# Pre-norm graph convolution with normalised adjacency, batch norm, leaky ReLU, residual

A Trainium2 kernel in raw Bass, and a series of changes to it. Each change is traced through the code, then its result is given.

`make_schedule` builds one list of steps over the 16 x 16 grid of 512 x 512 adjacency tiles, and every compute engine walks that list with its own queue. Row sums of row g give `deg`; the gpsimd queue then runs `scale_group(g)` at the use of tile (g, g), multiplying the rows of `y` in place by `dinv`, so any other tile in column c may be used only after the use of (c, c). Tiles below the diagonal are summed and used on arrival, the next three above it wait in `keep`, and the rest are loaded again later through the five-slot `ring`. Each use is transposed into `tp`, split into `hi` and `lo`, and multiplied by `ysplit` into one of two `acc` banks, where chains of uses follow one another through `evacuated`. Closed chains are folded into `z`, scaled, transposed and put through batch norm, leaky ReLU and the residual add, all ordered by counting semaphores.

## The reference

~~~python
import numpy as np
import jax
import jax.numpy as jnp
def _softmax(x, axis=-1):
    return jax.nn.softmax(x, axis=axis)
def _gelu(x):
    return jax.nn.gelu(x, approximate=True)
def _silu(x):
    return jax.nn.silu(x)
def _sigmoid(x):
    return jax.nn.sigmoid(x)
def _layernorm(x, axis=-1, eps=1e-05):
    m = jnp.mean(x, axis=axis, keepdims=True)
    v = jnp.var(x, axis=axis, keepdims=True)
    return (x - m) / jnp.sqrt(v + eps)
def _scatter_add(tgt, idx, src, axis=0):
    return tgt.at[idx].add(src)
def _segment_sum(src, seg, n):
    return jax.ops.segment_sum(src, seg, n)
kernel_name = 'mk_adj_preln_d1_adj_r2_1d6a3f'
def setup_inputs(seed: int=0):
    np.random.seed(seed)
    _w = jnp.asarray
    def _rec_inputs():
        import jax
        import jax.numpy as jnp
        _gk = jax.random.key(seed)
        x = 0.0002141 + 1 * jax.random.normal(jax.random.fold_in(_gk, 1), (8192, 64), jnp.float32)
        _a = jax.random.bernoulli(jax.random.fold_in(_gk, 2), 0.000976562, (8192, 8192))
        _a = jnp.logical_or(_a, jnp.eye(8192, dtype=bool))
        _af = _a.astype(jnp.float32)
        _af = _af * jax.random.uniform(jax.random.fold_in(_gk, 3), (8192, 8192), jnp.float32, 0.05, 1)
        adj = _af
        return (x, adj)
    x, adj = _rec_inputs()
    def _L0_gnn_setup():
        import jax, jax.numpy as jnp
        import numpy as np
        N = 6144
        D_IN = 64
        D_OUT = 64
        BN_EPS = 1e-05
        LEAKY_SLOPE = 0.01
        def _normalize_adj(A):
            n = A.shape[0]
            idx = jnp.arange(n)
            A = A.at[idx, idx].add(1.0)
            d = jax.lax.rsqrt(A.sum(axis=1))
            return d[:, None] * A * d[None, :]
        key = jax.random.key(seed)
        k_h, k_w, k_b, k_a = jax.random.split(key, 4)
        H = jax.random.normal(k_h, (N, D_IN), dtype=jnp.float32)
        W = jax.random.normal(k_w, (D_IN, D_OUT), dtype=jnp.float32) * (1.0 / np.sqrt(D_IN))
        b = jax.random.normal(k_b, (D_OUT,), dtype=jnp.float32) * 0.01
        gamma = jnp.ones((D_OUT,), dtype=jnp.float32)
        beta = jnp.zeros((D_OUT,), dtype=jnp.float32)
        A = jax.random.uniform(k_a, (N, N), dtype=jnp.float32)
        return {'H': H, 'W': W, 'b': b, 'gamma': gamma, 'beta': beta, 'A': A}
    _L0_gnn_all = _L0_gnn_setup()
    _L0_gnn_in = {k: v for k, v in _L0_gnn_all.items() if k in ('W', 'b', 'gamma', 'beta')}
    del _L0_gnn_all
    return {'x': x, 'adj': adj, 'L0_gnn_W': _L0_gnn_in['W'], 'L0_gnn_b': _L0_gnn_in['b'], 'L0_gnn_gamma': _L0_gnn_in['gamma'], 'L0_gnn_beta': _L0_gnn_in['beta']}
def reference(x, adj, L0_gnn_W, L0_gnn_b, L0_gnn_gamma, L0_gnn_beta):
    import jax
    import jax.numpy as jnp
    def _L0_gnn_ref(H, W, b, gamma, beta, A):
        import jax, jax.numpy as jnp
        import numpy as np
        N = 6144
        D_IN = 64
        D_OUT = 64
        BN_EPS = 1e-05
        LEAKY_SLOPE = 0.01
        def _normalize_adj(A):
            n = A.shape[0]
            idx = jnp.arange(n)
            A = A.at[idx, idx].add(1.0)
            d = jax.lax.rsqrt(A.sum(axis=1))
            return d[:, None] * A * d[None, :]
        A_hat = _normalize_adj(A)
        X = H @ W + b
        out = A_hat @ X
        mean = out.mean(axis=0)
        var = out.var(axis=0)
        out = (out - mean) * jax.lax.rsqrt(var + BN_EPS) * gamma + beta
        return jax.nn.leaky_relu(out, negative_slope=LEAKY_SLOPE)
    h = jnp.maximum(_layernorm(x, axis=-1), 0.0)
    x = x + _L0_gnn_ref(h, L0_gnn_W, L0_gnn_b, L0_gnn_gamma, L0_gnn_beta, adj)
    return x
_drawn_inputs = setup_inputs
def setup_inputs(seed=0):
    import zlib
    import numpy as np
    out = dict(_drawn_inputs(seed))
    spreads = {'L0_gnn_gamma': (1.0, 0.2), 'L0_gnn_beta': (0.0, 0.1)}
    factors = {'L0_gnn_b': 22.399}
    for name, (base, spread) in spreads.items():
        noise = np.random.default_rng([zlib.crc32(name.encode()), seed]).standard_normal(out[name].shape)
        drawn = base * np.exp(spread * noise) if base else spread * noise
        out[name] = jnp.asarray(drawn.astype(out[name].dtype))
    for name, factor in factors.items():
        out[name] = (out[name] * factor).astype(out[name].dtype)
    return out
~~~

## The kernel

This version passes the check below.

~~~python
from contextlib import ExitStack
import concourse.bass as bass
from concourse import mybir
P = 128
N = 8192
F = 64
TS = 512
G = N // TS
RB = TS // P
RING = 5
DEPTH = 5
LAG = DEPTH - 1
BAND = 3
N_KEEP = (BAND + 1) * BAND
EARLY = {8: (0, 1), 9: (2, 3)}
EARLY_TO = 8
LAST_ROWS = (0, 12, 1, 13, 2, 14, 3, 4, 5, 6, 7, 8, 9, 10, 11)
CH = 8
CB = N // P // CH
LN_EPS = 1e-5
BN_EPS = 1e-5
SLOPE = 0.01
def make_schedule():
    steps, uses, loads, chains = [], [], [], []
    count = dict(ring=0, v=0, a=0)
    arrived = {}
    kept = {}
    busy = dict(v=0.0, a=0.0)
    def load(g, c, again=False):
        if c == g:
            place = ("diag", 0)
        elif not again and 0 < c - g <= BAND:
            place = ("keep", (g % (BAND + 1)) * BAND + c - g - 1)
        else:
            place = ("ring", count["ring"] % RING)
            count["ring"] += 1
        arrived[place] = arrived.get(place, 0) + 1
        loads.append(dict(g=g, c=c, place=place, nth=arrived[place], sum=None, use=None))
        if place[0] != "ring":
            kept[(g, c)] = loads[-1]
        return loads[-1]
    def new_chain(acc):
        chains.append(dict(acc=acc, uses=[]))
        return chains[-1]
    def add_use(ld, chain):
        u = dict(g=ld["g"], c=ld["c"], chain=chain, load=ld, m=len(uses))
        uses.append(u)
        chain["uses"].append(u)
        ld["use"] = u
        busy["v"] += 2.4
        busy["a"] += 1.9
        return u
    def summed(ld):
        for e in busy:
            busy[e] *= 0.9
        by = "v" if ld["c"] == ld["g"] or busy["v"] + 2.2 <= busy["a"] + 2.45 else "a"
        busy[by] += 2.2 if by == "v" else 2.45
        count[by] += 1
        ld["sum"] = (by, count[by])
    row_chain = {}
    for g in range(G):
        row_chain[g] = new_chain(g % 2)
        lower, upper = list(range(g)), list(range(g + 1 + BAND, G)) + list(range(g + 1, min(g + 1 + BAND, G)))
        order = []
        while lower or upper:
            if len(lower) * (G - 1 - g) >= len(upper) * g and lower:
                order.append(lower.pop(0))
            else:
                order.append(upper.pop(0))
        extra = []
        if g >= 1:
            extra.append((g - 1, g - 1, False, row_chain[g - 1]))
        if g >= BAND + 1:
            chain = new_chain((g - 1) % 2)
            r = g - 1 - BAND
            extra += [(r, c, False, chain) for c in range(r + 1, r + 1 + BAND)]
        for r in EARLY.get(g, ()):
            chain = new_chain((g - 1) % 2)
            extra += [(r, c, True, chain) for c in range(r + 1 + BAND, EARLY_TO)]
        first = min(2, g - 1)
        gap = max(1, (G - 1 - BAND - first) // (len(extra) + 1))
        lowers = since = 0
        def do_extra():
            r, c, again, chain = extra.pop(0)
            ld = load(r, c, True) if again else kept[(r, c)]
            steps.append(dict(kind="use", g=r, c=c, load=ld, use=add_use(ld, chain)))
        for c in order:
            started = lowers > first or (lowers == first and c < g)
            if extra and started and (since % gap == 0 or c == g - 1 and extra[0][0:2] == (g - 1, g - 1)):
                do_extra()
            since += started
            while 0 < c - g <= BAND and any(r == g - 1 - BAND for r, *_ in extra):
                do_extra()
            ld = load(g, c)
            u = None
            if c < g:
                u = add_use(ld, row_chain[g])
                lowers += 1
            summed(ld)
            steps.append(dict(kind="tile", g=g, c=c, load=ld, use=u))
        while extra:
            do_extra()
        ld = load(g, g)
        summed(ld)
        steps.append(dict(kind="diag", g=g, c=g, load=ld, use=None, sums_a=count["a"]))
    for step, then in zip(steps, steps[1:] + [None]):
        own = [step["load"]] if step["kind"] == "tile" else []
        step["sums"] = step.get("sums", []) + own
        if own and step["use"] is None and then and then["use"]:
            step["sums"], then["sums"] = [], step["sums"]
    acc = 0
    for n, g in enumerate(LAST_ROWS):
        chain = new_chain(acc)
        acc = 1 - acc
        start = (EARLY_TO if g < EARLY_TO - BAND - 1 else g + 1 + BAND) if g < G - 1 - BAND else g + 1
        for i, c in enumerate(range(start, G)):
            if n == 0 and i == 2:
                ld = kept[(G - 1, G - 1)]
                steps.append(dict(kind="use", g=G - 1, c=G - 1, load=ld, sums=[], use=add_use(ld, row_chain[G - 1])))
            ld = kept[(g, c)] if c - g <= BAND else load(g, c, True)
            steps.append(dict(kind="use", g=g, c=c, load=ld, sums=[], use=add_use(ld, chain)))
    chains.sort(key=lambda ch: ch["uses"][-1]["m"])
    rows = [ch["uses"][0]["g"] for ch in chains]
    finals = 0
    for k, ch in enumerate(chains):
        ch["k"], ch["g"] = k, rows[k]
        ch["opens"] = rows[k] not in rows[:k]
        ch["final"] = finals if rows[k] not in rows[k + 1:] else None
        finals += ch["final"] is not None
        begins = ch["uses"][0]["m"]
        before = [o["k"] for o in chains[:k] if o["acc"] == ch["acc"]]
        assert all(chains[o]["uses"][-1]["m"] < begins for o in before)
        ch["after"] = max(before, default=None)
    assert finals == G and len(uses) == G * G
    return steps, uses, loads, chains
def layer_kernel(nc, x, adj, w, b, gamma, beta, consts, out):
    fp32, fp32r = mybir.dt.float32, mybir.dt.float32r
    ACT, ALU, AX = mybir.ActivationFunctionType, mybir.AluOpType, mybir.AxisListType
    steps, uses, loads, chains = make_schedule()
    close_at = {}
    for ch in chains:
        for stage in range(1, 4):
            close_at.setdefault(ch["uses"][-1]["m"] + stage, []).append((stage, ch))
    n_uses = len(uses)
    adj_t = adj.rearrange("(g r p) (c k) -> g c p r k", p=P, r=RB, k=TS)
    x_t = x.rearrange("(n p) f -> p n f", p=P)
    out_t = out.rearrange("(n p) f -> p n f", p=P)
    NB = N // P
    with ExitStack() as ctx:
        def sb(name, shape, dt=fp32):
            return ctx.enter_context(nc.sbuf_tensor(name, shape, dt))
        def sem(name):
            return ctx.enter_context(nc.semaphore(name))
        ring = sb("ring", [P, RING, RB, TS])
        diag = sb("diag", [P, RB, TS])
        keep = sb("keep", [P, N_KEEP, RB, TS])
        y = sb("y", [P, NB, F])
        z = sb("z", [P, NB * F])
        hi = sb("hi", [P, DEPTH, TS], fp32r)
        lo = sb("lo", [P, DEPTH, TS], fp32r)
        ysplit = sb("ysplit", [P, 2, RB, 2 * F], fp32r)
        closed = sb("closed", [P, TS])
        cst = sb("cst", [P, 2 * P + F])
        ident, half, fold = cst[:, 0:P], cst[:, P:2 * P], cst[:, 2 * P:2 * P + F]
        w2 = sb("w2", [P, 2 * F])
        bias = sb("bias", [P, F])
        gam, bet = sb("gam", [P, 1]), sb("bet", [P, 1])
        junk = sb("junk", [P, 2, TS], mybir.dt.bfloat16)
        rowsum = sb("rowsum", [P, 2, RB, G])
        deg = sb("deg", [P, G, RB])
        dinv = sb("dinv", [P, G, RB])
        power = sb("power", [P, CB])
        mean, var, rstd = sb("mean", [P, CB]), sb("var", [P, CB]), sb("rstd", [P, CB])
        xc = keep[:, N_KEEP - 1, 0].rearrange("p (b f) -> p b f", f=F)
        sq = keep[:, N_KEEP - 1, 1].rearrange("p (b f) -> p b f", f=F)
        stats = sb("stats", [P, G, 6])
        mv = sb("mv", [P, 2])
        fin = sb("fin", [P, 8])
        tail_x = keep[:, 0:2].rearrange("p a r k -> p (a r k)")
        tail_o = keep[:, 2:4].rearrange("p a r k -> p (a r k)")
        h_t = keep[:, N_KEEP - 1, 2]
        tp = [ctx.enter_context(nc.psum_tensor(f"tp{j}", [P, TS], fp32)) for j in range(DEPTH)]
        acc = [ctx.enter_context(nc.psum_tensor(f"acc{j}", [P, TS], fp32)) for j in range(2)]
        m0 = ctx.enter_context(nc.psum_tensor("m0", [P, TS], fp32))
        def tile(place):
            kind, n = place
            return diag[:] if kind == "diag" else (ring if kind == "ring" else keep)[:, n]
        ring_in = [sem(f"ring_in{s}") for s in range(RING)]
        keep_in = [sem(f"keep_in{s}") for s in range(N_KEEP)]
        diag_in = sem("diag_in")
        x_in, small_in, const_in, w_in = sem("x_in"), sem("small_in"), sem("const_in"), sem("w_in")
        w_zero = sem("w_zero")
        sums_v, sums_a = sem("sums_v"), sem("sums_a")
        diag_ready = sem("diag_ready")
        tp_ready, hi_ready, lo_ready = sem("tp_ready"), sem("hi_ready"), sem("lo_ready")
        used = sem("used")
        y_hi, y_lo = sem("y_hi"), sem("y_lo")
        chain_done = sem("chain_done")
        evacuated, folded, combined = sem("evacuated"), sem("folded"), sem("combined")
        scaled, z_tp, z_stat, z_copied = sem("scaled"), sem("z_tp"), sem("z_stat"), sem("z_copied")
        deg_ready, dinv_ready, y_ready = sem("deg_ready"), sem("dinv_ready"), sem("y_ready")
        v_step, p_step = sem("v_step"), sem("p_step")
        power_set = sem("power_set")
        xc_ready, sq_ready, var_ready, rstd_ready = sem("xc_ready"), sem("sq_ready"), sem("var_ready"), sem("rstd_ready")
        h_ready, ht_tp, ht_ready, x_mm, x_ready = sem("h_ready"), sem("ht_tp"), sem("ht_ready"), sem("x_mm"), sem("x_ready")
        xl_in = sem("xl_in")
        mv_ready, mean_mm, q_ready, var_mm, bnv_ready, bnr_ready, ab_ready = (
            sem(n) for n in ("mv_ready", "mean_mm", "q_ready", "var_mm", "bnv_ready", "bnr_ready", "ab_ready"))
        affine, act_done, out_tp, out_ready, out_st = sem("affine"), sem("act_done"), sem("out_tp"), sem("out_ready"), sem("out_st")
        def wait_load(eng, ld):
            kind, n = ld["place"]
            eng.wait_ge(diag_in if kind == "diag" else (ring_in if kind == "ring" else keep_in)[n], 16 * ld["nth"])
        def in_turn(step, by, part_of_use, part_of_sum):
            parts = [(ld, r) for ld in step["sums"] if ld["sum"][0] == by for r in range(RB)]
            slots = RB if step["use"] else 1
            for j in range(slots):
                for ld, r in parts[len(parts) * j // slots:len(parts) * (j + 1) // slots]:
                    part_of_sum(ld, r)
                if step["use"]:
                    part_of_use(step["use"]["m"], j)
        def prologue(n, stage):
            n -= stage
            return n // 4 if 0 <= n < 4 * CH and n % 4 == 0 else None
        block = ctx.enter_context(nc.Block())
        @block.sync
        def _(sp):
            sp.dma_start(z[:], x_t).then_inc(x_in, 16)
            last = {}
            for ld in loads:
                before = last.get(ld["place"])
                if before is not None:
                    if before["sum"]:
                        by, nth = before["sum"]
                        sp.wait_ge(sums_v if by == "v" else sums_a, nth if by == "v" else RB * nth)
                    if before["use"]:
                        sp.wait_ge(tp_ready, RB * (before["use"]["m"] + 1))
                kind, n = ld["place"]
                s = diag_in if kind == "diag" else (ring_in if kind == "ring" else keep_in)[n]
                sp.dma_start(tile(ld["place"]), adj_t[ld["g"], ld["c"]]).then_inc(s, 16)
                last[ld["place"]] = ld
            sp.wait_ge(tp_ready, RB * (1 + max(u["m"] for u in uses if u["load"]["place"][0] == "keep")))
            sp.dma_start(tail_x, x_t).then_inc(xl_in, 16)
            for t in range(CH):
                sp.wait_ge(out_ready, t + 1)
                sp.dma_start(out_t[:, CB * t:CB * (t + 1), :],
                             tail_o[:, CB * F * t:CB * F * (t + 1)]).then_inc(out_st, 16)
            sp.wait_ge(out_st, 16 * CH)
        @block.gpsimd
        def _(pool):
            nc.gpsimd.memset(power[:], -0.5).then_inc(power_set, 1)
            pool.wait_ge(power_set, 1)
            seen_groups = [0]
            def scale_group(g):
                pool.wait_ge(deg_ready, g + 1)
                nc.gpsimd.tensor_tensor(dinv[:, g], deg[:, g], power[:, 0:RB], ALU.pow).then_inc(dinv_ready, 1)
                pool.wait_ge(dinv_ready, g + 1)
                pool.wait_ge(x_ready, g // 2 + 1)
                rows = y[:, RB * g:RB * (g + 1), :]
                nc.gpsimd.tensor_tensor(rows, rows, dinv[:, g].unsqueeze(2).to_broadcast([P, RB, F]),
                                        ALU.mult).then_inc(y_ready, 1)
                pool.wait_ge(y_ready, g + 1)
            for n, step in enumerate(steps):
                u = step["use"]
                if u is not None:
                    m, c = u["m"], u["c"]
                    if c == u["g"]:
                        scale_group(c)
                    if m >= 2:
                        pool.wait_ge(used, RB * (m - 1))
                    rows = y[:, RB * c:RB * (c + 1), :]
                    s = ysplit[:, m % 2]
                    nc.gpsimd.tensor_copy(s[:, :, 0:F], rows).then_inc(y_hi, 1)
                    pool.wait_ge(y_hi, m + 1)
                    nc.gpsimd.tensor_tensor(s[:, :, F:2 * F], rows, s[:, :, 0:F].bitcast(fp32),
                                            ALU.subtract).then_inc(y_lo, 1)
                t = prologue(n, 1)
                if t is not None:
                    pool.wait_ge(var_ready, t + 1)
                    nc.gpsimd.tensor_tensor(rstd[:], var[:], power[:], ALU.pow).then_inc(rstd_ready, 1)
            pool.wait_ge(bnv_ready, 1)
            nc.gpsimd.tensor_tensor(fin[:, 3:4], fin[:, 2:3], power[:, 0:1], ALU.pow).then_inc(bnr_ready, 1)
        @block.tensor
        def _(pe):
            def transposes(u, j):
                v = RB * u["m"] + j
                if j == 0:
                    if u["load"]["place"][0] == "diag":
                        pe.wait_ge(diag_ready, u["g"] + 1)
                    else:
                        wait_load(pe, u["load"])
                if v >= DEPTH:
                    pe.wait_ge(lo_ready, v - DEPTH + 1)
                for r in range(RB):
                    last = nc.tensor.transpose(tp[v % DEPTH][:, P * r:P * (r + 1)],
                                               tile(u["load"]["place"])[:, r, P * j:P * (j + 1)], ident)
                last.then_inc(tp_ready, 1)
            def products(u, j):
                m, ch = u["m"], u["chain"]
                first, last = u is ch["uses"][0], u is ch["uses"][-1]
                bank = acc[ch["acc"]][:]
                v = RB * m + j
                if j == 0:
                    pe.wait_ge(y_lo, m + 1)
                    if first and ch["after"] is not None:
                        pe.wait_ge(evacuated, ch["after"] + 1)
                pe.wait_ge(hi_ready, v + 1)
                nc.tensor.matmul(bank, ysplit[:, m % 2, j, :], hi[:, v % DEPTH, :],
                                 start=first and j == 0, stop=False)
                pe.wait_ge(lo_ready, v + 1)
                nc.tensor.matmul(bank, ysplit[:, m % 2, j, :], lo[:, v % DEPTH, :],
                                 start=False, stop=last and j == RB - 1).then_inc(used, 1)
            def close(stage, ch):
                k, g, f = ch["k"], ch["g"], ch["final"]
                if stage == 2:
                    pe.wait_ge(evacuated, k + 1)
                    if k >= 1:
                        pe.wait_ge(combined, k)
                        if before := [o["final"] for o in chains[:k] if o["final"] is not None]:
                            pe.wait_ge(z_copied, before[-1] + 1)
                    else:
                        pe.wait_ge(x_ready, CH)
                    for r in range(RB):
                        last = nc.tensor.matmul(m0[:, F * r:F * (r + 1)], closed[:, P * r:P * (r + 1)], fold,
                                                start=True, stop=True)
                    last.then_inc(folded, 1)
                if stage == 3 and f is not None:
                    pe.wait_ge(scaled, f + 1)
                    for r in range(2):
                        last = nc.tensor.transpose(m0[:, P * r:P * (r + 1)],
                                                   z[:, 2 * P * g + P * r:2 * P * g + P * (r + 1)], ident)
                    last.then_inc(z_tp, 1)
            pe.wait_ge(const_in, 16)
            u_done = 0
            for n, step in enumerate(steps):
                t = prologue(n, 3)
                if t is not None:
                    pe.wait_ge(h_ready, t + 1)
                    if t >= 1:
                        pe.wait_ge(x_ready, t)
                    for r in range(RB):
                        last = nc.tensor.transpose(m0[:, P * r:P * (r + 1)],
                                                   xc[:, 2 * r:2 * r + 2, :].rearrange("p b f -> p (b f)"), ident)
                    last.then_inc(ht_tp, 1)
                t = prologue(n, 4)
                if t is not None:
                    if t == 0:
                        pe.wait_ge(w_in, 32)
                    pe.wait_ge(ht_ready, t + 1)
                    for r in range(RB):
                        last = nc.tensor.matmul(m0[:, P * r:P * (r + 1)], h_t[:, P * r:P * (r + 1)], w2[:],
                                                start=True, stop=True)
                    last.then_inc(x_mm, 1)
                u = step["use"]
                if u is None:
                    continue
                for j in range(RB):
                    transposes(u, j)
                    v = RB * u["m"] + j - LAG
                    if v >= 0:
                        products(uses[v // RB], v % RB)
                for stage, ch in close_at.get(u["m"], ()):
                    close(stage, ch)
            for v in range(RB * n_uses - LAG, RB * n_uses):
                products(uses[v // RB], v % RB)
            for m in range(n_uses, n_uses + 3):
                for stage, ch in close_at.get(m, ()):
                    close(stage, ch)
            pe.wait_ge(mv_ready, 1)
            pe.wait_ge(z_copied, G)
            nc.tensor.matmul(m0[:, 0:1], half, mv[:, 0:1], start=True, stop=True).then_inc(mean_mm, 1)
            pe.wait_ge(q_ready, 1)
            nc.tensor.matmul(m0[:, 0:1], half, fin[:, 1:2], start=True, stop=True).then_inc(var_mm, 1)
            for t in range(CH):
                pe.wait_ge(act_done, t + 1)
                if t >= DEPTH:
                    pe.wait_ge(out_ready, t - DEPTH + 1)
                for r in range(RB):
                    at = CB * F * t + P * r
                    last = nc.tensor.transpose(tp[t % DEPTH][:, P * r:P * (r + 1)], z[:, at:at + P], ident)
                last.then_inc(out_tp, 1)
        @block.scalar
        def _(act):
            act.dma_start(cst[:], consts).then_inc(const_in, 16)
            act.wait_ge(w_zero, 1)
            act.dma_start(w2[0:F, 0:F], w).then_inc(w_in, 16)
            act.dma_start(w2[F:P, F:P], w).then_inc(w_in, 16)
            act.dma_start(bias[:], b.unsqueeze(0).to_broadcast([P, F])).then_inc(small_in, 16)
            for s, v in ((gam, gamma), (bet, beta)):
                for half_at in (0, F):
                    act.dma_start(s[half_at:half_at + F, :], v.unsqueeze(1)).then_inc(small_in, 16)
            def close(stage, ch):
                k, g, f = ch["k"], ch["g"], ch["final"]
                if stage == 1:
                    act.wait_ge(used, RB * (ch["uses"][-1]["m"] + 1))
                    if k >= 1:
                        act.wait_ge(folded, k)
                    nc.scalar.activation(closed[:], acc[ch["acc"]][:], ACT.Copy).then_inc(evacuated, 1)
                if stage == 3 and f is not None:
                    act.wait_ge(z_stat, f + 1)
                    nc.scalar.activation(z[:, 2 * P * g:2 * P * (g + 1)], m0[:, 0:2 * P],
                                         ACT.Copy).then_inc(z_copied, 1)
            def round_hi(m, j):
                v = RB * m + j
                act.wait_ge(tp_ready, v + 1)
                if v >= DEPTH:
                    act.wait_ge(used, v - DEPTH + 1)
                nc.scalar.activation(hi[:, v % DEPTH, :], tp[v % DEPTH][:], ACT.Copy).then_inc(hi_ready, 1)
            def sum_rows(ld, r):
                g, c, nth = ld["g"], ld["c"], ld["sum"][1]
                if r == 0:
                    wait_load(act, ld)
                    if g >= 2:
                        act.wait_ge(deg_ready, g - 1)
                done = RB * (nth - 1) + r
                if done >= 2:
                    act.wait_ge(sums_a, done - 1)
                nc.scalar.activation(junk[:, r % 2, :], tile(ld["place"])[:, r, :], ACT.Copy,
                                           accum_out=rowsum[:, g % 2, r, c:c + 1]).then_inc(sums_a, 1)
            for n, step in enumerate(steps):
                u = step["use"]
                in_turn(step, "a", round_hi, sum_rows)
                t = prologue(n, 0)
                if t is not None:
                    act.wait_ge(xc_ready, t + 1)
                    nc.scalar.activation(sq, xc, ACT.Square).then_inc(sq_ready, 1)
                t = prologue(n, 3)
                if t is not None:
                    act.wait_ge(ht_tp, t + 1)
                    if t >= 1:
                        act.wait_ge(x_mm, t)
                    nc.scalar.activation(h_t, m0[:], ACT.Copy).then_inc(ht_ready, 1)
                if u is not None:
                    for stage, ch in close_at.get(u["m"], ()):
                        close(stage, ch)
            for m in range(n_uses, n_uses + 3):
                for stage, ch in close_at.get(m, ()):
                    close(stage, ch)
            act.wait_ge(ab_ready, 1)
            for t in range(CH):
                part = z[:, CB * F * t:CB * F * (t + 1)]
                nc.scalar.activation(part, part, ACT.Identity, bias=fin[:, 6:7],
                                     scale=fin[:, 5:6]).then_inc(affine, 1)
        @block.vector
        def _(dve):
            nc.vector.memset(w2[:], 0.0).then_inc(w_zero, 1)
            own = [0]
            def link(ins):
                own[0] += 1
                ins.then_inc(v_step, 1)
                dve.wait_ge(v_step, own[0])
            def close(stage, ch):
                k, g, f = ch["k"], ch["g"], ch["final"]
                zg = z[:, 2 * P * g:2 * P * (g + 1)]
                if stage == 2:
                    dve.wait_ge(folded, k + 1)
                    rows = zg.rearrange("p (r f) -> p r f", f=F)
                    new = m0[:, 0:2 * P].rearrange("p (r f) -> p r f", f=F)
                    if ch["opens"]:
                        ins = nc.vector.tensor_copy(zg, m0[:, 0:2 * P])
                    else:
                        ins = nc.vector.tensor_tensor(rows, new, rows, ALU.add)
                    ins.then_inc(combined, 1)
                    if f is not None:
                        dve.wait_ge(combined, k + 1)
                        dve.wait_ge(dinv_ready, g + 1)
                        nc.vector.tensor_tensor(rows, rows, dinv[:, g].unsqueeze(2).to_broadcast([P, RB, F]),
                                                ALU.mult).then_inc(scaled, 1)
                if stage == 3 and f is not None:
                    dve.wait_ge(z_tp, f + 1)
                    nc.vector.bn_stats(stats[:, f, :], m0[:, 0:2 * P]).then_inc(z_stat, 1)
            def take_lo(m, j):
                v = RB * m + j
                dve.wait_ge(hi_ready, v + 1)
                if v >= DEPTH:
                    dve.wait_ge(used, v - DEPTH + 1)
                nc.vector.tensor_tensor(lo[:, v % DEPTH, :], tp[v % DEPTH][:], hi[:, v % DEPTH, :].bitcast(fp32),
                                        ALU.subtract).then_inc(lo_ready, 1)
            def sum_rows(ld, r):
                if r == 0:
                    wait_load(dve, ld)
                at = rowsum[:, ld["g"] % 2, r, ld["c"]:ld["c"] + 1]
                ins = nc.vector.tensor_reduce(at, tile(ld["place"])[:, r, :], AX.X, ALU.add)
                if r == RB - 1:
                    ins.then_inc(sums_v, 1)
            for n, step in enumerate(steps):
                u, g, c = step["use"], step["g"], step["c"]
                in_turn(step, "v", take_lo, sum_rows)
                if step["kind"] == "diag":
                    wait_load(dve, step["load"])
                    for r in range(RB):
                        at = diag[:, r, P * r:P * (r + 1)]
                        last = nc.vector.tensor_tensor(at, at, ident, ALU.add)
                    last.then_inc(diag_ready, 1)
                    dve.wait_ge(diag_ready, g + 1)
                    nc.vector.tensor_reduce(rowsum[:, g % 2, :, c:c + 1], diag[:], AX.X, ALU.add).then_inc(sums_v, 1)
                    dve.wait_ge(sums_v, step["load"]["sum"][1])
                    dve.wait_ge(sums_a, RB * step["sums_a"])
                    nc.vector.tensor_reduce(deg[:, g].unsqueeze(2), rowsum[:, g % 2], AX.X, ALU.add).then_inc(deg_ready, 1)
                t = prologue(n, 0)
                if t is not None:
                    xs = z[:, CB * F * t:CB * F * (t + 1)].rearrange("p (b f) -> p b f", f=F)
                    if t == 0:
                        dve.wait_ge(x_in, 16)
                        dve.wait_ge(const_in, 16)
                        dve.wait_ge(small_in, 80)
                    else:
                        dve.wait_ge(ht_tp, t)
                    link(nc.vector.tensor_reduce(mean[:].unsqueeze(2), xs, AX.X, ALU.add))
                    link(nc.vector.tensor_scalar(mean[:], mean[:], 1.0 / F, None, ALU.mult))
                    nc.vector.tensor_tensor(xc, xs, mean[:].unsqueeze(2).to_broadcast([P, CB, F]),
                                            ALU.subtract).then_inc(xc_ready, 1)
                t = prologue(n, 1)
                if t is not None:
                    dve.wait_ge(sq_ready, t + 1)
                    link(nc.vector.tensor_reduce(var[:].unsqueeze(2), sq, AX.X, ALU.add))
                    nc.vector.tensor_scalar(var[:], var[:], 1.0 / F, LN_EPS, ALU.mult, ALU.add).then_inc(var_ready, 1)
                t = prologue(n, 2)
                if t is not None:
                    dve.wait_ge(rstd_ready, t + 1)
                    link(nc.vector.tensor_scalar(xc, xc, 0.0, None, ALU.max))
                    nc.vector.tensor_tensor(xc, xc, rstd[:].unsqueeze(2).to_broadcast([P, CB, F]),
                                            ALU.mult).then_inc(h_ready, 1)
                t = prologue(n, 5)
                if t is not None:
                    dve.wait_ge(x_mm, t + 1)
                    nc.vector.tensor_tensor(y[:, CB * t:CB * (t + 1), :],
                                            m0[:].rearrange("p (b f) -> p b f", f=F),
                                            bias[:].unsqueeze(1).to_broadcast([P, CB, F]), ALU.add).then_inc(x_ready, 1)
                if u is not None:
                    for stage, ch in close_at.get(u["m"], ()):
                        close(stage, ch)
            for m in range(n_uses, n_uses + 3):
                for stage, ch in close_at.get(m, ()):
                    close(stage, ch)
            dve.wait_ge(z_stat, G)
            nc.vector.bn_aggr(mv[:], stats[:].rearrange("p g s -> p (g s)")).then_inc(mv_ready, 1)
            dve.wait_ge(mean_mm, 1)
            dve.wait_ge(mv_ready, 1)
            link(nc.vector.tensor_copy(fin[:, 4:5], m0[:, 0:1]))
            link(nc.vector.tensor_tensor(fin[:, 0:1], mv[:, 0:1], fin[:, 4:5], ALU.subtract))
            link(nc.vector.tensor_tensor(fin[:, 1:2], fin[:, 0:1], fin[:, 0:1], ALU.mult))
            nc.vector.tensor_tensor(fin[:, 1:2], fin[:, 1:2], mv[:, 1:2], ALU.add).then_inc(q_ready, 1)
            dve.wait_ge(var_mm, 1)
            nc.vector.tensor_scalar(fin[:, 2:3], m0[:, 0:1], BN_EPS, None, ALU.add).then_inc(bnv_ready, 1)
            dve.wait_ge(bnr_ready, 1)
            link(nc.vector.tensor_tensor(fin[:, 5:6], fin[:, 3:4], gam[:], ALU.mult))
            link(nc.vector.tensor_tensor(fin[:, 7:8], fin[:, 4:5], fin[:, 5:6], ALU.mult))
            nc.vector.tensor_tensor(fin[:, 6:7], bet[:], fin[:, 7:8], ALU.subtract).then_inc(ab_ready, 1)
            def leaky(t):
                dve.wait_ge(affine, t + 1)
                part = z[:, CB * F * t:CB * F * (t + 1)]
                nc.vector.scalar_tensor_tensor(part, part, SLOPE, part, ALU.mult, ALU.max).then_inc(act_done, 1)
            leaky(0)
            dve.wait_ge(xl_in, 16)
            for t in range(CH):
                if t + 1 < CH:
                    leaky(t + 1)
                dve.wait_ge(out_tp, t + 1)
                span = slice(CB * F * t, CB * F * (t + 1))
                nc.vector.tensor_tensor(tail_o[:, span], tp[t % DEPTH][:], tail_x[:, span],
                                        ALU.add).then_inc(out_ready, 1)
def kernel(x, adj, L0_gnn_W, L0_gnn_b, L0_gnn_gamma, L0_gnn_beta):
    import numpy as np
    import concourse.bacc as bacc
    from concourse.bass_utils import run_bass_kernel_spmd
    eye = np.eye(P, dtype=np.float32)
    same = np.tile(np.eye(F, dtype=np.float32), (2, 1))
    consts = np.concatenate([eye, 0.5 * np.tile(same, (1, 2)), same], axis=1)
    arrays = {"x": x, "adj": adj, "w": L0_gnn_W, "b": L0_gnn_b, "gamma": L0_gnn_gamma, "beta": L0_gnn_beta,
              "consts": consts}
    arrays = {f"{k}_dram": np.ascontiguousarray(v) for k, v in arrays.items()}
    nc = bacc.Bacc("TRN2", target_bir_lowering=False, num_devices=1)
    args = [nc.dram_tensor(k, v.shape, mybir.dt.from_np(v.dtype), kind="ExternalInput").ap()
            for k, v in arrays.items()]
    out = nc.dram_tensor("out_dram", (N, F), mybir.dt.float32, kind="ExternalOutput").ap()
    layer_kernel(nc, *args, out)
    return run_bass_kernel_spmd(nc, [arrays], core_ids=[0]).results[0]["out_dram"]
~~~

## The check

Each version is built for the chip and then run in the instruction-level simulator with its race detector on. The run must end, and the outputs must be finite and agree with the reference within bounds. A version can fail by a data race (a PSUM bank conflict among them), a semaphore race, a deadlock, NaN or inf, wrong values, a read of memory that it has not written, or a refusal by the build. The simulator fills memory that was never written with NaN and refuses most reads of bytes that still belong to an earlier tile.

## Change 1, to the kernel above

~~~diff
--- before.py
+++ after.py
@@ -144,7 +144,7 @@
     n_uses = len(uses)
     adj_t = adj.rearrange("(g r p) (c k) -> g c p r k", p=P, r=RB, k=TS)
     x_t = x.rearrange("(n p) f -> p n f", p=P)
-    out_t = out.rearrange("(n p) f -> p n f", p=P)
+    tail_rows = [v.rearrange("(t g h q i) f -> g q t h (i f)", t=CH, g=2, h=2, i=RB) for v in (x, out)]
     NB = N // P
     with ExitStack() as ctx:
         def sb(name, shape, dt=fp32):
@@ -176,8 +176,8 @@
         stats = sb("stats", [P, G, 6])
         mv = sb("mv", [P, 2])
         fin = sb("fin", [P, 8])
-        tail_x = keep[:, 0:2].rearrange("p a r k -> p (a r k)")
-        tail_o = keep[:, 2:4].rearrange("p a r k -> p (a r k)")
+        tail_x = keep[:, 0:2].rearrange("p a r k -> p (a r k)").rearrange("p (t h k) -> p t h k", t=CH, h=2)
+        tail_o = keep[:, 2:4].rearrange("p a r k -> p (a r k)").rearrange("p (t h k) -> p t h k", t=CH, h=2)
         h_t = keep[:, N_KEEP - 1, 2]
         tp = [ctx.enter_context(nc.psum_tensor(f"tp{j}", [P, TS], fp32)) for j in range(DEPTH)]
         acc = [ctx.enter_context(nc.psum_tensor(f"acc{j}", [P, TS], fp32)) for j in range(2)]
@@ -239,12 +239,14 @@
                 sp.dma_start(tile(ld["place"]), adj_t[ld["g"], ld["c"]]).then_inc(s, 16)
                 last[ld["place"]] = ld
             sp.wait_ge(tp_ready, RB * (1 + max(u["m"] for u in uses if u["load"]["place"][0] == "keep")))
-            sp.dma_start(tail_x, x_t).then_inc(xl_in, 16)
+            for g in range(2):
+                for h in range(2):
+                    sp.dma_start(tail_x[F * g:F * (g + 1), :, h], tail_rows[0][g][:, :, h]).then_inc(xl_in, 16)
             for t in range(CH):
                 sp.wait_ge(out_ready, t + 1)
-                sp.dma_start(out_t[:, CB * t:CB * (t + 1), :],
-                             tail_o[:, CB * F * t:CB * F * (t + 1)]).then_inc(out_st, 16)
-            sp.wait_ge(out_st, 16 * CH)
+                for g in range(2):
+                    sp.dma_start(tail_rows[1][g][:, t], tail_o[F * g:F * (g + 1), t]).then_inc(out_st, 16)
+            sp.wait_ge(out_st, 16 * 2 * CH)
         @block.gpsimd
         def _(pool):
             nc.gpsimd.memset(power[:], -0.5).then_inc(power_set, 1)
@@ -319,8 +321,8 @@
                             pe.wait_ge(z_copied, before[-1] + 1)
                     else:
                         pe.wait_ge(x_ready, CH)
-                    for r in range(RB):
-                        last = nc.tensor.matmul(m0[:, F * r:F * (r + 1)], closed[:, P * r:P * (r + 1)], fold,
+                    for at, r in enumerate((0, 2, 1, 3)):
+                        last = nc.tensor.matmul(m0[:, F * at:F * (at + 1)], closed[:, P * r:P * (r + 1)], fold,
                                                 start=True, stop=True)
                     last.then_inc(folded, 1)
                 if stage == 3 and f is not None:
@@ -375,8 +377,8 @@
                 if t >= DEPTH:
                     pe.wait_ge(out_ready, t - DEPTH + 1)
                 for r in range(RB):
-                    at = CB * F * t + P * r
-                    last = nc.tensor.transpose(tp[t % DEPTH][:, P * r:P * (r + 1)], z[:, at:at + P], ident)
+                    every_fourth = z[:, CB * F * t:CB * F * (t + 1)].rearrange("p (m i) -> p i m", i=RB)[:, r]
+                    last = nc.tensor.transpose(tp[t % DEPTH][:, P * r:P * (r + 1)], every_fourth, ident)
                 last.then_inc(out_tp, 1)
         @block.scalar
         def _(act):
@@ -463,7 +465,9 @@
                     if f is not None:
                         dve.wait_ge(combined, k + 1)
                         dve.wait_ge(dinv_ready, g + 1)
-                        nc.vector.tensor_tensor(rows, rows, dinv[:, g].unsqueeze(2).to_broadcast([P, RB, F]),
+                        pairs = zg.rearrange("p (r h f) -> p r h f", h=2, f=F)
+                        d = dinv[:, g].rearrange("p (h r) -> p r h", h=2)
+                        nc.vector.tensor_tensor(pairs, pairs, d.unsqueeze(3).to_broadcast([P, 2, 2, F]),
                                                 ALU.mult).then_inc(scaled, 1)
                 if stage == 3 and f is not None:
                     dve.wait_ge(z_tp, f + 1)
@@ -551,13 +555,15 @@
                 part = z[:, CB * F * t:CB * F * (t + 1)]
                 nc.vector.scalar_tensor_tensor(part, part, SLOPE, part, ALU.mult, ALU.max).then_inc(act_done, 1)
             leaky(0)
-            dve.wait_ge(xl_in, 16)
+            dve.wait_ge(xl_in, 64)
             for t in range(CH):
                 if t + 1 < CH:
                     leaky(t + 1)
                 dve.wait_ge(out_tp, t + 1)
-                span = slice(CB * F * t, CB * F * (t + 1))
-                nc.vector.tensor_tensor(tail_o[:, span], tp[t % DEPTH][:], tail_x[:, span],
+                rows, x_rows, o_rows = tp[t % DEPTH][:], tail_x[:, t], tail_o[:, t]
+                nc.vector.tensor_tensor(o_rows.rearrange("p h (i f) -> p h i f", f=F),
+                                        rows.rearrange("p (i h f) -> p h i f", h=2, f=F),
+                                        x_rows.rearrange("p h (i f) -> p h i f", f=F),
                                         ALU.add).then_inc(out_ready, 1)
 def kernel(x, adj, L0_gnn_W, L0_gnn_b, L0_gnn_gamma, L0_gnn_beta):
     import numpy as np
~~~

The change folds each row group's blocks in the order (0, 2, 1, 3), transposes every fourth column of `z` in the tail, and moves x and out through `tail_rows` in per-half transfers. Two things are to be checked: whether `every_fourth`, `tail_x` and `tail_o` name the same matrix row at each partition and column, and whether `dinv` as rearranged into `d` matches the folded block order in `pairs`.

Column P*r + p of `closed` is row 128r + p of its group, so the order (0, 2, 1, 3) puts row block 2h + r at block 2r + h. After the stage 3 transposes, z[64h + f, 256g + q] is row 512g + 256h + q. For slice t, `every_fourth` takes columns 4m + r, so `tp` partition m, column 128r + 64h + f holds row 1024t + 512(m // 64) + 256h + 4(m % 64) + r. In `tail_rows` q has 8192 / 128 = 64 values, and row 1024t + 512g + 256h + 4q + i goes to partition 64g + q, slot (t, h), column 64i + f. With m = 64g + q and r = i the rows agree, and the add's views pair i, h and f. Four loads bring `xl_in` to 64; sixteen stores bring `out_st` to 256.

`pairs` names block 2r + h by (r, h). `d`, built with "p (h r) -> p r h", reads `dinv` column 2h + r there, the row block the fold stored. Blocks 0, 1, 2, 3 get columns 0, 2, 1, 3, and every chain of a row adds in that block order.

Verdict: it passes the check.

Result: the version passed the check.

## Change 2, to the kernel above

~~~diff
--- before.py
+++ after.py
@@ -77,7 +77,7 @@
         for r in EARLY.get(g, ()):
             chain = new_chain((g - 1) % 2)
             extra += [(r, c, True, chain) for c in range(r + 1 + BAND, EARLY_TO)]
-        first = min(2, g - 1)
+        first = min(4, g - 1)
         gap = max(1, (G - 1 - BAND - first) // (len(extra) + 1))
         lowers = since = 0
         def do_extra():
~~~

The change raises the cap in `first` from 2 to 4, which from row 4 on moves the point at which `do_extra` may begin and alters `gap` in most of those rows. Two things are to be checked: whether the use of (g - 1, g - 1), with its `scale_group`, still precedes the use of tile (g, g - 1), and whether every kept tile of row g - 1 - BAND is used before its `keep` slot is loaded again.

`lower` is consumed in ascending order, so at lower tile c the count `lowers` equals c. `first = min(4, g - 1)` never exceeds g - 1, so `started` is true at c == g - 1. On the first started tile `since` is 0, and 0 % gap is 0 for any gap, so `do_extra` pops the head of `extra` before that tile's `add_use`. The head is (g - 1, g - 1) unless the `while` loop has already popped it. The gpsimd queue follows this order, and `scale_group` waits for `y_ready` before the next copy, so (g, g - 1) copies scaled rows.

A kept tile of row r lies in slot (r % 4) * 3 + c - r - 1, so row g reuses the slots of row g - 4. Before `load(g, c)`, the loop `while 0 < c - g <= BAND` pops until no extra has r == g - 1 - BAND. In row 4 tile (4, 5) thus follows (3, 3), (0, 1), (0, 2) and (0, 3). The reload waits for `tp_ready` at RB * (m + 1), and the Trainium skill's page "TensorE: Matmul & The Clock Gate" states that matmuls complete in program order.

Verdict: it passes the check.

Result: the version passed the check.

## Change 3, to the kernel above

~~~diff
--- before.py
+++ after.py
@@ -15,6 +15,8 @@
 EARLY = {8: (0, 1), 9: (2, 3)}
 EARLY_TO = 8
 LAST_ROWS = (0, 12, 1, 13, 2, 14, 3, 4, 5, 6, 7, 8, 9, 10, 11)
+START = 2
+NEAR = 3
 CH = 8
 CB = N // P // CH
 LN_EPS = 1e-5
@@ -77,7 +79,7 @@
         for r in EARLY.get(g, ()):
             chain = new_chain((g - 1) % 2)
             extra += [(r, c, True, chain) for c in range(r + 1 + BAND, EARLY_TO)]
-        first = min(2, g - 1)
+        first = min(3, g - 1)
         gap = max(1, (G - 1 - BAND - first) // (len(extra) + 1))
         lowers = since = 0
         def do_extra():
~~~

The change adds the constants `START` and `NEAR`, which no line shown reads, and raises the cap in `first` from 2 to 3. Two things are to be checked: whether chains that share an `acc` bank still follow one another without overlap, and whether the use of (g - 1, g - 1) still comes before tile (g, g - 1) reads `y` through `ysplit`.

`row_chain[g]` sits on bank g % 2, and every extra chain of row g on (g - 1) % 2. On that second bank row g brings first (g - 1, g - 1), the last use of `row_chain[g - 1]`, then the three kept uses, then any `EARLY` chain. `extra.pop(0)` keeps that order wherever the pops fall. `while extra` empties the list before row g + 1 opens `row_chain[g + 1]` on the same bank. Chains on one bank therefore do not overlap, and the first product of each but the bank's first waits for `evacuated` at `ch["after"] + 1`.

With `first = min(3, g - 1)`, rows 1 to 3 keep 0, 1 and 2, and rows from 4 on get 3, still no more than g - 1. Lower tiles come in ascending order, so at c == g - 1 `lowers` is g - 1 and `started` is true; `since` is 0 on the first started tile, which pops the diagonal use if it is still there. In row 4 the order is 0, 8, 9, 10, 1, 11, 12, 13, 2, 14, 15, 5, 3, 6, 7: the `while` loop at c = 5 pops (3, 3) ahead of (4, 3). `scale_group(3)` precedes that copy into `ysplit`.

Verdict: it passes the check.

Result: the version passed the check.

## Change 4, on top of change 3

~~~diff
--- before.py
+++ after.py
@@ -79,16 +79,16 @@
         for r in EARLY.get(g, ()):
             chain = new_chain((g - 1) % 2)
             extra += [(r, c, True, chain) for c in range(r + 1 + BAND, EARLY_TO)]
-        first = min(3, g - 1)
+        first = min(4, g - 1)
         gap = max(1, (G - 1 - BAND - first) // (len(extra) + 1))
         lowers = since = 0
         def do_extra():
             r, c, again, chain = extra.pop(0)
             ld = load(r, c, True) if again else kept[(r, c)]
             steps.append(dict(kind="use", g=r, c=c, load=ld, use=add_use(ld, chain)))
-        for c in order:
-            started = lowers > first or (lowers == first and c < g)
-            if extra and started and (since % gap == 0 or c == g - 1 and extra[0][0:2] == (g - 1, g - 1)):
+        for at, c in enumerate(order):
+            started = at >= START
+            if extra and (started and since % gap == 0 or c == g - 1 and extra[0][0:2] == (g - 1, g - 1)):
                 do_extra()
             since += started
             while 0 < c - g <= BAND and any(r == g - 1 - BAND for r, *_ in extra):
@@ -97,7 +97,6 @@
             u = None
             if c < g:
                 u = add_use(ld, row_chain[g])
-                lowers += 1
             summed(ld)
             steps.append(dict(kind="tile", g=g, c=c, load=ld, use=u))
         while extra:
~~~

The change lets extras begin at position `START` of `order` instead of after a count of lower tiles, frees the forced diagonal use from `started`, and raises the cap in `first` to 4. Two things are to be checked: whether `diag_ready` and `deg_ready` can always be reached before the earlier diagonal use waits on them, and whether `y` of group g - 1 is scaled before tile (g, g - 1) uses it.

The diagonal step of row g - 1 is appended before any step of row g, and no sum moves past it, because sums shift only into a step with a use. On the vector queue it waits for the `diag` load, `sums_v`, and `sums_a` at RB * `step["sums_a"]`, all fed by row g - 1 or earlier. The `diag` load waits for the use of (g - 2, g - 2), an extra of row g - 1. ACT's sums of row g - 1 wait for `deg_ready` at g - 2, set by row g - 3. Both semaphores reach g without any step of row g, wherever in that row the diagonal use stands.

At `at` = 2 `since` is 0, so 0 % gap pops (g - 1, g - 1) if it is still there. In row 1 tile 0 stands at `at` = 0, where the clause `c == g - 1 and extra[0][0:2] == (g - 1, g - 1)` pops it without `started`. In row 2 an upper tile follows tile 0, since 1 * 13 < 13 * 2, so (2, 1) comes no sooner than `at` = 2. For g >= 3 the g-th lower tile cannot either. `scale_group(g - 1)` thus runs before the use of (g, g - 1) in each row from 1 on.

Verdict: it passes the check.

Result: the version passed the check.

## Change 5, on top of change 2

~~~diff
--- before.py
+++ after.py
@@ -12,7 +12,7 @@
 LAG = DEPTH - 1
 BAND = 3
 N_KEEP = (BAND + 1) * BAND
-EARLY = {8: (0, 1), 9: (2, 3)}
+EARLY = {5: (0,), 8: (1,), 9: (2, 3)}
 EARLY_TO = 8
 LAST_ROWS = (0, 12, 1, 13, 2, 14, 3, 4, 5, 6, 7, 8, 9, 10, 11)
 CH = 8
@@ -77,7 +77,7 @@
         for r in EARLY.get(g, ()):
             chain = new_chain((g - 1) % 2)
             extra += [(r, c, True, chain) for c in range(r + 1 + BAND, EARLY_TO)]
-        first = min(4, g - 1)
+        first = min(3, g - 1)
         gap = max(1, (G - 1 - BAND - first) // (len(extra) + 1))
         lowers = since = 0
         def do_extra():
~~~

The change moves the early chain of row 0 from g = 8 to g = 5 in `EARLY` and lowers the cap in `first` from 4 to 3. Two things are to be checked: whether the `acc` chains placed at g = 5 run one after another without overlap, and whether `y` for every c up to `EARLY_TO` - 1 has been through `scale_group` when row 0's early uses copy it into `ysplit`.

In row 5 all extra chains take bank (5 - 1) % 2 = 0. `pop(0)` gives (4, 4), which ends `row_chain[4]`, then (1, 2), (1, 3), (1, 4), then (0, 4) to (0, 7). The next chain on bank 0 is `row_chain[6]`, opened after `while extra` has emptied the list. Each chain's first product waits for `evacuated`, so the chains do not overlap.

`scale_group(c)` runs only at a use with `c == u["g"]`. The use (5, 5) is an extra of row 6, (6, 6) of row 7 and (7, 7) of row 8. When row 5's extras reach the gpsimd queue, groups 0 to 4 of `y` are scaled, so (0, 4) is right. For (0, 5), (0, 6) and (0, 7), `nc.gpsimd.tensor_copy(s[:, :, 0:F], rows)` takes rows that still lack `dinv`. `LAST_ROWS` starts row 0 at `EARLY_TO` = 8, so these uses are the only contribution of columns 2560 to 4095 to rows 0 to 511. The closing multiply by `dinv[:, 0]` supplies the row factor alone. Rows of group 0 come out wrong, and batch norm's mean and variance with them.

Verdict: it gives wrong values.

Result: the version gave wrong values.

~~~text
output 0 (8192, 64): relative error 8.570e-02 (under 2e-2 is asked for); farthest at (134, 24): 6.252283573150635 for 1.6316828727722168
~~~

## Change 6, on top of change 1

~~~diff
--- before.py
+++ after.py
@@ -377,8 +377,8 @@
                 if t >= DEPTH:
                     pe.wait_ge(out_ready, t - DEPTH + 1)
                 for r in range(RB):
-                    every_fourth = z[:, CB * F * t:CB * F * (t + 1)].rearrange("p (m i) -> p i m", i=RB)[:, r]
-                    last = nc.tensor.transpose(tp[t % DEPTH][:, P * r:P * (r + 1)], every_fourth, ident)
+                    at = CB * F * t + P * r
+                    last = nc.tensor.transpose(tp[t % DEPTH][:, P * r:P * (r + 1)], z[:, at:at + P], ident)
                 last.then_inc(out_tp, 1)
         @block.scalar
         def _(act):
~~~

The change has the tail transposes read P consecutive columns of `z` in place of every fourth column, and leaves the rest of the tail as it was. Two things are to be checked: whether each partition and column of `tp` holds the row that `tail_x` and `tail_o` place there, and whether the transposes of each t read only columns of `z` that `act_done` covers.

In the version it starts from, z[64h + f, 512t + n] holds row 1024t + 512(n // 256) + 256h + n % 256, because the fold stores blocks in the order (0, 2, 1, 3). The transposes now read n = 128r + m, so `tp` partition m, column 128r + 64h + f holds row 1024t + 512(r // 2) + 256h + 128(r % 2) + m. `tail_x` and `tail_o` follow `tail_rows`: partition m = 64g + q, slot h, column 64i + f is row 1024t + 512(m // 64) + 256h + 4(m % 64) + i. The add pairs i with r. At t = 0, h = 0, m = 0, r = 1, `tp` has row 128 while `tail_x` has row 1. For each t and h only (m, r) = (0, 0) and (127, 3) agree.

The transposes for t cover columns 512t to 512t + 511, the span that `leaky(t)` writes, and the tensor queue waits for `act_done` at t + 1, so that ordering holds. What is added is a finished row of the wrong index: all but two of the 512 rows per t and h receive another row's layer output.

Verdict: it gives wrong values.

Result: the version gave wrong values.

~~~text
output 0 (8192, 64): relative error 6.884e-01 (under 2e-2 is asked for); farthest at (7725, 53): 9.626383781433105 for 0.020299438387155533
~~~

## Change 7, on top of change 3

~~~diff
--- before.py
+++ after.py
@@ -79,7 +79,7 @@
         for r in EARLY.get(g, ()):
             chain = new_chain((g - 1) % 2)
             extra += [(r, c, True, chain) for c in range(r + 1 + BAND, EARLY_TO)]
-        first = min(3, g - 1)
+        first = min(5, g - 1)
         gap = max(1, (G - 1 - BAND - first) // (len(extra) + 1))
         lowers = since = 0
         def do_extra():
~~~

The change raises the cap in `first` from 3 to 5, which sets a later start for the extras of the larger rows. Two things are to be checked: whether the diagonal use of g - 1 is still forced before tile (g, g - 1) needs scaled `y`, and whether extras left to the final `while extra` loop keep the order of chains on each `acc` bank.

`first = min(5, g - 1)` stays at or below g - 1, and at lower tile c `lowers` is c, so at c == g - 1 `started` is true. If (g - 1, g - 1) still heads `extra` there, the clause `c == g - 1 and extra[0][0:2] == (g - 1, g - 1)` pops it before the tile's `add_use`. An earlier pop through `since` = 0 or the `while` loop only moves it ahead. `scale_group(g - 1)` therefore precedes the copy for (g, g - 1).

Row 8 leaves extras over. Its order is 0, 12, 1, 13, 2, 14, 3, 15, 4, 9, 5, 10, 6, 11, 7. At c = 9 the `while` loop pops (7, 7), (4, 5), (4, 6), (4, 7). `started` begins at c = 5 with a gap of 1, so five tiles pop (0, 4) to (0, 7) and (1, 5), and `while extra` pops (1, 6) and (1, 7). All four chains are on bank 1 and keep list order. `row_chain[9]`, the next on bank 1, opens in row 9. `row_chain[8]` stays on bank 0, so no two chains share a bank at once.

Verdict: it passes the check.

Result: the version passed the check.
